# A change to a kernel

A Trainium2 kernel in Tile for eight cores. Each change is traced through the code before it is run; then its result is given, and at the end why.

## The inputs

From the reference program:

~~~python
kernel_name = 'mk_xattn_ffn_d1_seqx_r4_768578'
~~~

The reference program's inputs, by name, type and shape, before any split over the cores:

~~~text
x: bfloat16 [4, 512, 256]
ctx_1024: bfloat16 [4, 512, 256]
L0_xattn_Wq: bfloat16 [256, 256]
L0_xattn_bq: bfloat16 [256]
L0_xattn_Wk: bfloat16 [256, 256]
L0_xattn_bk: bfloat16 [256]
L0_xattn_Wv: bfloat16 [256, 256]
L0_xattn_bv: bfloat16 [256]
L0_xattn_Wo: bfloat16 [256, 256]
L0_xattn_bo: bfloat16 [256]
L0_ffn_norm_w: bfloat16 [256]
L0_ffn_wq: bfloat16 [256, 2048]
L0_ffn_keys: bfloat16 [8, 64, 2, 128]
L0_ffn_expert_down: bfloat16 [4096, 256]
L0_ffn_expert_up: bfloat16 [4096, 256]
~~~

## The kernel

This version passes the check below.

~~~python
import concourse.bass as bass
import concourse.tile as tile
from concourse import mybir
from concourse.masks import make_identity
dt = mybir.dt
A = mybir.AluOpType
AF = mybir.ActivationFunctionType
F32, F32R, BF16, F16, I32 = dt.float32, dt.float32r, dt.bfloat16, dt.float16, dt.int32
AX = mybir.AxisListType
EPS = 1e-5
SHIFT = 4.0
REC_MIN, REC_MAX = 1.0 / 60000, 20.0
SPLIT = (32, 0, 16, 0, 32, 0, 32, 16)
R8 = ("core_a", "core_b", "hbm")
def input_shard_spec():
    return {
        "x": (("core_a", "core_b"), "hbm", None),
        "ctx_1024": (("core_a", "core_b"), None, None),
        "L0_ffn_wq": (None, R8),
        "L0_ffn_keys": (R8, None, None, None),
        "L0_ffn_expert_down": (R8, None),
    }
def kernel(tc, ins, outs):
    nc = tc.nc
    with tc.sbuf_pool(name="cst", bufs=1) as cst, tc.sbuf_pool(name="wk", bufs=2) as wk, tc.psum_pool(
        name="ps", bufs=1
    ) as pp:
        with tc.manual_schedule():
            unsafe = body(tc, ins, outs, cst, wk, pp, False)
        with tc.If(unsafe > 0):
            with tc.manual_schedule():
                body(tc, ins, outs, cst, wk, pp, True)
def body(tc, ins, outs, cst, wk, pp, safe):
    nc = tc.nc
    V, S, G, T = nc.vector, nc.scalar, nc.gpsimd, nc.tensor
    x_in = ins["x"][0]
    c_in = ins["ctx_1024"][0]
    GROUPS = [list(range(8))]
    def sb(name, shape, d=BF16, tag=None):
        return cst.tile(shape, d, name=name, **({"tag": tag} if tag else {}))
    def pbig(name="big"):
        return pp.tile([128, 1024], F32, name=name, tag="big", bufs=2)
    def pone(d=F32, n=512):
        return pp.tile([128, n], d, name="one", tag="one", bufs=3)
    def pacc(name):
        return pp.tile([128, 512], F32, name=name, tag="acc", bufs=1)
    xs = sb("xs", [128, 2, 256])
    cs = sb("cs", [128, 4, 256])
    w_k, w_q, w_v, w_o = (sb(n, [128, 2, 256]) for n in ("w_k", "w_q", "w_v", "w_o"))
    rows = sb("rows", [4, 256])
    borow = sb("borow", [1, 256])
    nwb = sb("nwb", [128, 256])
    wq2 = sb("wq2", [128, 2, 256])
    keys = sb("keys", [64, 256])
    dn = sb("dn", [128, 4, 256])
    up = sb("up", [128, 32, 256])
    def ld(eng, t, src):
        eng.dma_start(out=t, in_=src)
    def wsrc(n):
        return ins[n].rearrange("(k p) n -> p k n", p=128)
    ld(nc.sync, xs[:], x_in.rearrange("(n p) d -> p n d", p=128))
    ld(nc.scalar, w_q[:], wsrc("L0_xattn_Wq"))
    ld(nc.sync, cs[:], c_in.rearrange("(n p) d -> p n d", p=128))
    ld(nc.sync, w_k[:], wsrc("L0_xattn_Wk"))
    for i, n in enumerate(("L0_xattn_bq", "L0_xattn_bk", "L0_xattn_bv", "L0_ffn_norm_w")):
        ld(nc.sync, rows[i : i + 1, :], ins[n][:].unsqueeze(0))
    ld(nc.sync, w_v[:], wsrc("L0_xattn_Wv"))
    ld(nc.sync, keys[:], ins["L0_ffn_keys"].rearrange("h n p d -> (h n) (p d)"))
    ld(nc.sync, wq2[:], wsrc("L0_ffn_wq"))
    ld(nc.sync, w_o[:], wsrc("L0_xattn_Wo"))
    ld(nc.sync, borow[:], ins["L0_xattn_bo"][:].unsqueeze(0))
    ld(nc.sync, dn[:], ins["L0_ffn_expert_down"].rearrange("(a b) d -> b a d", b=128))
    ld(nc.sync, nwb[:], ins["L0_ffn_norm_w"][:].unsqueeze(0).broadcast_to([128, 256]))
    usrc = ins["L0_ffn_expert_up"].rearrange("(j p) d -> p j d", j=32)
    def load_up():
        for i in range(2):
            ld(nc.scalar, up[:, 16 * i : 16 * i + 16, :], usrc[:, 16 * i : 16 * i + 16, :])
    zer = sb("zer", [128, 512], BF16)
    V.memset(zer[:], 0.0)
    idb = sb("idb", [128, 128], BF16)
    make_identity(nc, idb[:])
    mhalf = sb("mhalf", [128, 2], F32)
    V.memset(mhalf[:], -0.5)
    nshift = sb("nshift", [128, 1], F32)
    V.memset(nshift[:], -SHIFT)
    m0 = sb("m0", [128, 8], F32)
    V.memset(m0[:], 1.0)
    avg = sb("avg", [128, 128], BF16)
    V.memset(avg[:], -1.0 / 256)
    idf = sb("idf", [128, 128], F32)
    make_identity(nc, idf[:])
    def warm(k):
        ps = pone()
        for _ in range(k):
            T.matmul(ps[:], zer[:, 0:128], zer[:], start=True, stop=True)
    warm(4)
    xmv = sb("xmv", [128, 2, 2], F32)
    xve = sb("xve", [128, 2], F32)
    xrs = sb("xrs", [128, 2], F32)
    xT = sb("xT", [128, 2, 256])
    xps = pone(BF16, 1024)
    for n in range(2):
        for k in range(2):
            T.transpose(xps[:, 256 * k + 128 * n : 256 * k + 128 * n + 128], xs[:, n, 128 * k : 128 * k + 128], idb[:])
    for n in range(2):
        st = wk.tile([128, 6], F32, name="st")
        V.bn_stats(st[:], xs[:, n, :])
        V.bn_aggr(xmv[:, n, :], st[:])
        if n == 0:
            V.tensor_copy(xT[:].rearrange("p k t -> p (k t)"), xps[:, 0:512])
    V.tensor_scalar(xve[:], xmv[:, :, 1], EPS, None, A.add)
    G.tensor_tensor(xrs[:], xve[:], mhalf[:], A.pow)
    msk = sb("msk", [128, 8], F32)
    G.affine_select(out=m0[:], in_=m0[:], pattern=[[-16, 8]], compare_op=A.is_ge, fill=0.0, base=0, channel_multiplier=1)
    G.affine_select(out=msk[:], in_=m0[:], pattern=[[16, 8]], compare_op=A.is_ge, fill=0.0, base=15, channel_multiplier=-1)
    vaug = sb("vaug", [128, 4, 16, 17], F16)
    G.memset(vaug[:], 1.0)
    qp = pbig("qp")
    qp1 = pacc("qp1")
    for dst, lhs in (
        (qp[:, 0:256], [avg[:], avg[:]]),
        (qp[:, 256:512], [xT[:, k, 0:128] for k in range(2)]),
        (qp1[:, 0:256], [xT[:, k, 128:256] for k in range(2)]),
    ):
        for k in range(2):
            T.matmul(dst, lhs[k], w_q[:, k, :], start=(k == 0), stop=(k == 1))
    cT = sb("cT", [128, 2, 512], tag="ev0")
    for k in range(2):
        ps = pone(BF16, 1024)
        for n in range(4):
            T.transpose(ps[:, 128 * n : 128 * n + 128], cs[:, n, 128 * k : 128 * k + 128], idb[:])
        S.copy(cT[:, k, :], ps[:, 0:512])
    bcol = sb("bcol", [128, 2, 4], F32)
    bps = pone(BF16, 1024)
    for g in range(2):
        T.transpose(bps[:, 4 * g : 4 * g + 4], rows[:, 128 * g : 128 * g + 128], idb[:4, :4])
    kT = sb("kT", [128, 2, 512], F32R, tag="ev1")
    qbd = sb("qbd", [128, 2, 2, 8, 128], F32R, tag="sh4")
    qT = sb("qT", [128, 2, 128], F32)
    xsum = sb("xsum", [128, 2], F32)
    wmean = sb("wmean", [128, 256], F32)
    qrow = wk.tile([128, 2, 256], F32, name="qrow", tag="gs", bufs=3)
    def kproj(g):
        ps = pone()
        for k in range(2):
            T.matmul(ps[:], w_k[:, k, 128 * g : 128 * g + 128], cT[:, k, :], start=(k == 0), stop=(k == 1))
        S.activation(kT[:, g, :], ps[:], AF.Identity, bias=bcol[:, g, 1:2])
    V.tensor_scalar(xsum[:], xmv[:, :, 0], 256.0, None, A.mult)
    V.tensor_copy(wmean[:], qp[:, 0:256])
    def qnorm(n):
        V.scalar_tensor_tensor(
            qrow[:, n, :], wmean[:], xsum[:, n : n + 1], qp1[:, 0:256] if n else qp[:, 256:512], A.mult, A.add
        )
        V.tensor_scalar(qrow[:, n, :], qrow[:, n, :], xrs[:, n : n + 1], None, A.mult)
        ps = pone()
        for g in range(2):
            T.transpose(ps[:, 128 * g : 128 * g + 128], qrow[:, n, 128 * g : 128 * g + 128], idf[:])
        return ps
    qt0 = qnorm(0)
    V.tensor_copy(bcol[:], bps[:, 0:8].rearrange("p (g f) -> p g f", g=2))
    kproj(0)
    kproj(1)
    for g in range(2):
        for hf in range(2):
            V.scalar_tensor_tensor(
                qbd[:, 0, g, 4 * hf : 4 * hf + 4],
                qt0[:, 128 * g : 128 * g + 128].unsqueeze(1).broadcast_to([128, 4, 128]),
                bcol[:, g, 0:1],
                msk[:, 4 * hf : 4 * hf + 4].unsqueeze(2).broadcast_to([128, 4, 128]),
                A.add,
                A.mult,
            )
    def qbd1():
        qt1 = qnorm(1)
        for g in range(2):
            V.tensor_scalar(qT[:, g, :], qt1[:, 128 * g : 128 * g + 128], bcol[:, g, 0:1], None, A.add)
            G.tensor_tensor(
                qbd[:, 1, g],
                qT[:, g, :].unsqueeze(1).broadcast_to([128, 8, 128]),
                msk[:].unsqueeze(2).broadcast_to([128, 8, 128]),
                A.mult,
            )
    iop = sb("iop", [128, 128, 4], BF16)
    iok = sb("iok", [128, 64], I32)
    Ps = {}
    ops = {}
    def block(b):
        if safe:
            return
        n, g, kb = b // 8, b // 4 % 2, b % 4
        if b % 4 == 0:
            Ps[n, g] = wk.tile([128, 4, 8, 128], F16, name="P", bufs=4)
        ps = pbig()
        for hf in range(2):
            T.matmul(
                ps[:, 512 * hf : 512 * hf + 512],
                kT[:, g, 128 * kb : 128 * kb + 128],
                qbd[:, n, g, 4 * hf : 4 * hf + 4, :],
                start=True,
                stop=True,
            )
        S.activation(Ps[n, g][:, kb].rearrange("p h t -> p (h t)"), ps[:], AF.Exp, bias=nshift[:], scale=0.25)
    def rowmax_attention(n):
        ops[n] = pacc("ops")
        buf = wk.tile([128, 4096], F16, name="P", tag="P", bufs=4)
        idh, pq, pt = buf[:, 0:128], buf[:, 512:1024], buf[:, 1024:1536]
        V.tensor_copy(idh, idb[:])
        mx = wk.tile([128, 1], F32, name="mx")
        for hh in range(16):
            g, h = hh // 8, hh % 8
            ps = pbig()
            T.matmul(ps[:, 0:512], qbd[:, n, g, h, :], kT[:, g, :], start=True, stop=True)
            V.tensor_reduce(mx[:], ps[:, 0:512], AX.X, A.max)
            V.tensor_scalar(mx[:], mx[:], -0.25, None, A.mult)
            S.activation(pq, ps[:, 0:512], AF.Exp, bias=mx[:], scale=0.25)
            tp = pp.tile([128, 2048], F16, name="big", tag="big", bufs=2)
            for kb in range(4):
                T.transpose(tp[:, 128 * kb : 128 * kb + 128], pq[:, 128 * kb : 128 * kb + 128], idh)
            V.tensor_copy(pt, tp[:, 0:512])
            for kb in range(4):
                T.matmul(
                    ops[n][:, 17 * hh : 17 * hh + 17], pt[:, 128 * kb : 128 * kb + 128], vaug[:, kb, hh, :], start=(kb == 0), stop=(kb == 3)
                )
    def pv(n, g, h0=0, h1=8):
        if safe:
            if g == 1:
                rowmax_attention(n)
            return
        if n not in ops:
            ops[n] = pacc("ops")
        for h in range(h0, h1):
            hh = 8 * g + h
            for kb in range(4):
                T.matmul(ops[n][:, 17 * hh : 17 * hh + 17], Ps[n, g][:, kb, h, :], vaug[:, kb, hh, :], start=(kb == 0), stop=(kb == 3))
    def values(n):
        ps = pone()
        for k in range(2):
            T.matmul(ps[:, 0:256], cT[:, k, 128 * n : 128 * n + 128], w_v[:, k, :], start=(k == 0), stop=(k == 1))
        V.tensor_copy(vaug[:, n, :, 0:16], ps[:, 0:256].rearrange("p (h d) -> p h d", h=16))
    wqT = sb("wqT", [128, 2, 2, 128])
    kyT = sb("kyT", [128, 2, 64])
    wpay = sb("wpay", [128, 2, 256])
    ew = sb("ew", [128, 8, 2, 2, 2, 64], tag="sh7")
    def fold1():
        ps = pone(BF16, 1024)
        for p in range(2):
            for k in range(2):
                i = 2 * p + k
                T.transpose(ps[:, 128 * i : 128 * i + 128], wq2[:, k, 128 * p : 128 * p + 128], idb[:])
            T.transpose(ps[:, 512 + 64 * p : 576 + 64 * p], keys[:, 128 * p : 128 * p + 128], idb[:64, :64])
        V.tensor_copy(kyT[:].rearrange("d p n -> d (p n)"), ps[:, 512:640])
        V.tensor_copy(wqT[:].rearrange("d p k e -> d (p k e)"), ps[:, 0:512])
    def fold2():
        ps = pone()
        for k in range(2):
            for p in range(2):
                i = 2 * k + p
                T.matmul(ps[:, 64 * i : 64 * i + 64], wqT[:, p, k, :], kyT[:, p, :], start=True, stop=True)
        for k in range(2):
            sl = slice(128 * k, 128 * k + 128)
            V.tensor_scalar(wpay[:, 0, sl], ps[:, sl], bcol[:, k, 3:4], None, A.mult)
            V.scalar_tensor_tensor(wpay[:, 1, sl], ps[:, sl], bcol[:, k, 3:4], wpay[:, 0, sl], A.mult, A.subtract)
        dst = ew[:].rearrange("q r a k p n -> q r (a k p n)")
        src = wpay[:].rearrange("q a f -> q (a f)")
        with tc.collective(replica_groups=GROUPS, shared_outs=[dst], sems=1) as cc:
            (recv,) = cc.sems
            cc.remote_dma_broadcast_einops(dst, src, remote_sem=recv, repeat="R p f -> S p R f")
            cc.wait_inc(recv, 16, acquire=[dst])
    dpay = sb("dpay", [128, 2, 4, 128])
    ed = sb("ed", [128, 8, 2, 4, 128])
    def down1():
        ps = pone(BF16, 1024)
        for k in range(2):
            for a in range(4):
                i = 4 * k + a
                T.transpose(ps[:, 128 * i : 128 * i + 128], dn[:, a, 128 * k : 128 * k + 128], idb[:])
        return ps
    def down2(ps):
        V.tensor_copy(dpay[:].rearrange("d k j p -> d (k j p)"), ps[:])
        dst = ed[:].rearrange("q r k j p -> q r (k j p)")
        src = dpay[:].rearrange("q k j p -> q (k j p)")
        with tc.collective(replica_groups=GROUPS, shared_outs=[dst], sems=1) as cc:
            (recv,) = cc.sems
            cc.remote_dma_broadcast_einops(dst, src, remote_sem=recv, repeat="R p f -> S p R f")
            cc.wait_inc(recv, 16, acquire=[dst])
    wor = sb("wor", [128, 2, 257], F32R)
    wm = sb("wm", [128, 2], F32)
    xc = sb("xc", [128, 2, 256], F32)
    bvr = sb("bvr", [128, 2, 128])
    ones = sb("ones", [1, 128])
    V.memset(ones[:], 1.0)
    bb = sb("bb", [128, 256], F32)
    def bias(dst, start, stop):
        T.matmul(dst, ones[:], borow[:], start=start, stop=False)
        for k in range(2):
            T.matmul(dst, bvr[:, k, :], w_o[:, k, :], start=False, stop=stop and k == 1)
    def base(n, dst):
        T.matmul(dst, idb[:], xs[:, n, :], start=True, stop=False)
        bias(dst, False, False)
    def prep_o():
        G.tensor_copy(wor[:, :, 0:256], w_o[:])
        V.tensor_reduce(wm[:], w_o[:], AX.X, A.add)
        V.tensor_scalar(wor[:, :, 256], wm[:], 1.0 / 256, None, A.mult)
    xb = wk.tile([128, 2, 256], F32, name="xb", tag="gs", bufs=3)
    def center1():
        ps = pone()
        bias(ps[:, 0:256], True, True)
        V.tensor_copy(bb[:], ps[:, 0:256])
        for n in range(2):
            G.tensor_tensor(xb[:, n, :], xs[:, n, :], bb[:], A.add)
    def center2():
        mvs = []
        for n in range(2):
            st = wk.tile([128, 6], F32, name="st")
            V.bn_stats(st[:], xb[:, n, :])
            mv = wk.tile([128, 2], F32, name="mv")
            mvs.append(mv)
            V.bn_aggr(mv[:], st[:])
        for n in range(2):
            G.tensor_tensor(xc[:, n, :], xb[:, n, :], mvs[n][:, 0:1].broadcast_to([128, 256]), A.subtract)
    xnTb = sb("xnTb", [128, 2, 256], BF16)
    yhT = sb("yhT", [128, 2, 2, 128])
    ylT = sb("ylT", [128, 2, 2, 128])
    comb = sb("comb", [128, 2], F32)
    wsc = sb("wsc", [128, 2], F32)
    s89 = sb("s89", [128, 2], F32)
    V.memset(s89[:], 8.0 / 9)
    for c in range(8):
        if SPLIT[c]:
            t0 = 32 * (c % 4)
            V.memset(s89[t0 : t0 + SPLIT[c], c // 4 : c // 4 + 1], 1.0)
    pqc = sb("pqc", [128, 32, 128])
    dcol = sb("dcol", [128, 8, 128])
    oT = sb("oT", [128, 2, 2, 128], F32R)
    pks = {}
    decs = {}
    recs = sb("recs", [128, 2, 16], F32)
    flag = sb("flag", [128, 4], F32)
    def range_check():
        V.tensor_reduce(flag[:, 0:1], recs[:].rearrange("p n h -> p (n h)"), AX.X, A.max)
        V.tensor_reduce(flag[:, 1:2], recs[:].rearrange("p n h -> p (n h)"), AX.X, A.min)
        V.tensor_scalar(flag[:, 2:3], flag[:, 0:1], REC_MAX, None, A.is_gt)
        V.scalar_tensor_tensor(flag[:, 3:4], flag[:, 1:2], REC_MIN, flag[:, 2:3], A.is_lt, A.add)
    def chain(n):
        ov = ops[n][:, 0:272].rearrange("p (h e) -> p h e", e=17)
        rec = recs[:, n, :]
        V.reciprocal(rec, ov[:, :, 16])
        o = wk.tile([128, 256], F32, name="o")
        V.tensor_tensor(
            o[:].rearrange("p (h d) -> p h d", h=16), ov[:, :, 0:16], rec.unsqueeze(2).broadcast_to([128, 16, 16]), A.mult
        )
        ps = pone()
        for k in range(2):
            T.transpose(ps[:, 128 * k : 128 * k + 128], o[:, 128 * k : 128 * k + 128], idf[:])
        yield
        V.tensor_copy(oT[:, n].rearrange("p k t -> p (k t)"), ps[:, 0:256])
        pa = pone()
        for k in range(2):
            T.matmul(pa[:, 0:257], oT[:, n, k, :], wor[:, k, :], start=(k == 0), stop=(k == 1))
        yield
        y = wk.tile([128, 256], F32, name="y")
        V.scalar_tensor_tensor(y[:], pa[:, 0:256], pa[:, 256:257], xc[:, n, :], A.subtract, A.add)
        pt = pone()
        for k in range(2):
            T.transpose(pt[:, 128 * k : 128 * k + 128], y[:, 128 * k : 128 * k + 128], idf[:])
        yield
        ptv = pt[:, 0:256].rearrange("p (k t) -> p k t", k=2)
        V.tensor_copy(yhT[:, n], ptv)
        V.tensor_tensor(ylT[:, n], ptv, yhT[:, n], A.subtract)
        pk = pks[n] = wk.tile([128, 16, 64], F32, name="pk")
        sps = []
        for p in range(2):
            sp = pone()
            sps.append(sp)
            i = 0
            for t, hl in ((yhT, 0), (yhT, 1), (ylT, 0)):
                for k in range(2):
                    T.matmul(sp[:], t[:, n, k, :], ew[:, :, hl, k, p, :], start=(i == 0), stop=(i == 5))
                    i += 1
            if p == 0:
                yield
        st = wk.tile([128, 6], F32, name="st")
        V.bn_stats(st[:], y[:])
        mv = wk.tile([128, 2], F32, name="mv")
        V.bn_aggr(mv[:], st[:])
        rs = wk.tile([128, 1], F32, name="rs")
        V.tensor_scalar(rs[:], mv[:, 1:2], 1.0 + EPS, EPS * EPS, A.mult, A.add)
        G.tensor_tensor(comb[:, n : n + 1], rs[:], mhalf[:, 0:1], A.pow)
        G.tensor_tensor(wsc[:, n : n + 1], comb[:, n : n + 1], s89[:, n : n + 1], A.mult)
        yn = wk.tile([128, 256], F32, name="yn", bufs=1)
        G.tensor_tensor(yn[:], y[:], comb[:, n : n + 1].broadcast_to([128, 256]), A.mult)
        yb = wk.tile([128, 256], BF16, name="yb")
        G.tensor_tensor(yb[:], yn[:], nwb[:], A.mult)
        yield
        for p in range(2):
            if p:
                yield
            V.scalar_tensor_tensor(
                pk[:, 8 * p : 8 * p + 8, :].bitcast(I32),
                sps[p][:].rearrange("p (a b) -> p a b", b=64).bitcast(I32),
                -64,
                iok[:].unsqueeze(1).broadcast_to([128, 8, 64]),
                A.bitwise_and,
                A.bitwise_or,
            )
        yield
        pt = pone(BF16, 1024)
        for k in range(2):
            T.transpose(pt[:, 128 * k : 128 * k + 128], yb[:, 128 * k : 128 * k + 128], idb[:])
        S.copy(xnTb[:, :, 128 * n : 128 * n + 128], pt[:, 0:256].rearrange("p (k t) -> p k t", k=2))
        yield
    dTs = {}
    def route(n):
        pk = pks[n]
        v = wk.tile([128, 16, 16], F32, name="v")
        def top16(dst, src, tmp, i0, cnt):
            for i in range(cnt):
                V.max(dst[:, i0 + i, 0:8], src[:, i0 + i, :])
            for i in range(cnt):
                V.match_replace(tmp[:, i, :], dst[:, i0 + i, 0:8], src[:, i0 + i, :], -3.0e38)
            for i in range(cnt):
                V.max(dst[:, i0 + i, 8:16], tmp[:, i, :])
        for i0 in range(0, 16, 2):
            if i0 % 4 == 0:
                pk2 = wk.tile([128, 4, 64], F32, name="pk2", bufs=1)
            top16(v, pk, pk2[:, i0 % 4 : i0 % 4 + 2, :], i0, 2)
            yield
        v1 = v[:, 0:8, :]
        v2 = v[:, 8:16, :]
        lb = wk.tile([128, 5, 8], F32, name="lb")
        i1 = wk.tile([128, 8, 16], I32, name="i1")
        i2 = wk.tile([128, 8, 16], I32, name="i2")
        c0 = wk.tile([128, 8], F32, name="c0")
        c1 = wk.tile([128, 8], F32, name="c1")
        c = wk.tile([128, 8], F32, name="c")
        u = wk.tile([128, 8, 16], F32, name="u")
        sm = wk.tile([128, 8, 62], F32, name="sm", bufs=1)
        ei = wk.tile([128, 8, 62], I32, name="ei", bufs=1)
        sp = wk.tile([128, 8, 62], F32, name="sp", bufs=1)
        sls = []
        off = 0
        for a0, na, nb in ((0, 2, 16), (2, 2, 5), (4, 4, 3), (8, 8, 1)):
            sls.append((slice(off, off + na * nb), a0, na, nb))
            off += na * nb
        def pairs(dst, x, y, g, op):
            sl, a0, na, nb = sls[g]
            shp = [128, 8, na, nb]
            V.tensor_tensor(
                dst[:, :, sl].rearrange("p h (a b) -> p h a b", a=na),
                x[:, :, a0 : a0 + na].unsqueeze(3).broadcast_to(shp),
                y[:, :, 0:nb].unsqueeze(2).broadcast_to(shp),
                op,
            )
        for i, (a, b) in enumerate(((3, 3), (15, 0), (0, 15), (7, 1), (1, 7))):
            V.tensor_tensor(lb[:, i, :], v1[:, :, a], v2[:, :, b], A.add)
        V.tensor_scalar(i1[:], v1.bitcast(I32), 63, 6, A.bitwise_and, A.logical_shift_left)
        V.tensor_reduce(c0[:], lb[:].rearrange("p i h -> p h i"), AX.X, A.max)
        V.tensor_scalar(i2[:], v2.bitcast(I32), 63, None, A.bitwise_and)
        V.tensor_scalar(c1[:], c0[:], 65.0 / 64, None, A.mult)
        pairs(ei, i1, i2, 3, A.bitwise_or)
        V.scalar_tensor_tensor(c[:], c0[:], 63.0 / 64, c1[:], A.mult, A.min)
        pairs(ei, i1, i2, 2, A.bitwise_or)
        V.tensor_tensor(u[:], v1, c[:].unsqueeze(2).broadcast_to([128, 8, 16]), A.subtract)
        pairs(ei, i1, i2, 1, A.bitwise_or)
        yield
        pairs(sm, u, v2, 0, A.add)
        for g in (3, 2, 1):
            pairs(sm, u, v2, g, A.add)
        pairs(ei, i1, i2, 0, A.bitwise_or)
        yield
        w = wk.tile([128, 8, 16], F32, name="w")
        for hh in range(2):
            hs = slice(4 * hh, 4 * hh + 4)
            V.scalar_tensor_tensor(
                sp[:, hs, :].rearrange("p a b -> p (a b)").bitcast(I32),
                sm[:, hs, :].rearrange("p a b -> p (a b)").bitcast(I32),
                -4096,
                ei[:, hs, :].rearrange("p a b -> p (a b)"),
                A.bitwise_and,
                A.bitwise_or,
            )
        yield
        for h0 in (0, 4):
            sp2 = wk.tile([128, 4, 62], F32, name="sp2", bufs=1)
            top16(w, sp, sp2, h0, 4)
            yield
        dec = decs[n] = wk.tile([128, 3, 128], BF16, name="dec")
        di = wk.tile([128, 2, 128], I32, name="di", bufs=1)
        ws = wk.tile([128, 8, 16], F32, name="ws")
        wf = w[:].rearrange("p h k -> p (h k)")
        V.tensor_scalar(di[:, 0, :], wf.bitcast(I32), 127, None, A.bitwise_and)
        V.tensor_scalar(di[:, 1, :], wf.bitcast(I32), 0xF80, 7, A.bitwise_and, A.logical_shift_right)
        V.tensor_tensor(ws[:], w[:], c[:].unsqueeze(2).broadcast_to([128, 8, 16]), A.add)
        V.tensor_copy(dec[:, 0:2, :], di[:])
        V.tensor_scalar(dec[:, 2, :], ws[:].rearrange("p h k -> p (h k)"), 0.0, wsc[:, n : n + 1], A.max, A.mult)
        ps = pone(BF16, 1024)
        dTs[n] = dT = wk.tile([128, 3, 128], BF16, name="dT")
        for i in (0, 1, 2):
            T.transpose(ps[:, 128 * i : 128 * i + 128], dec[:, i, :], idb[:])
        V.tensor_copy(dT[:].rearrange("p a b -> p (a b)"), ps[:, 0:384])
        yield
    gel = sb("gel", [128, 256, 32], BF16, tag="sh4")
    hid = sb("hid", [128, 256, 32], BF16, tag="sh7")
    def hidden(n):
        ts = slice(128 * n, 128 * n + 128)
        for j in range(0, 32, 8):
            ps = pbig("H")
            for i in range(8):
                for k in range(2):
                    T.matmul(
                        ps[:, 128 * i : 128 * i + 128], ed[:, (j + i) // 4, k, i % 4, :], xnTb[:, k, ts], start=(k == 0), stop=(k == 1)
                    )
            S.activation(gel[:, ts, j : j + 8].rearrange("p t j -> p j t"), ps[:].rearrange("p (j t) -> p j t", j=8), AF.Gelu)
            yield
    AB = {}
    def wrow(c, mul=G):
        n, ts = c // 4, slice(32 * (c % 4), 32 * (c % 4) + 32)
        Boh = wk.tile([128, 8, 32, 4], BF16, name="Boh", bufs=4)
        V.tensor_tensor(Boh[:], iop[:, 0:32, :].unsqueeze(1).broadcast_to([128, 8, 32, 4]), col(n, ts, 1, 32), A.is_equal)
        Bw = wk.tile([128, 8, 32, 4], BF16, name="Bw", bufs=4)
        mul.tensor_tensor(Bw[:], Boh[:], col(n, ts, 2, 32), A.mult)
        Aoh = wk.tile([128, 4096], BF16, name="Aoh", tag="P", bufs=4)
        gs = wk.tile([128, 32, 32], BF16, name="gs", bufs=3)
        AB[c] = (Aoh, Bw, gs)
    def col(n, ts, i, m):
        d = dTs[n][:, i, ts].rearrange("p (a b) -> p a b", b=4)
        return d.unsqueeze(2).broadcast_to([128, d.shape[1], m, 4])
    def acol(c, t):
        m = SPLIT[c]
        Aoh = AB[c][0]
        if t < m:
            return Aoh[:, 0 : 128 * m].rearrange("p (a q b) -> p a q b", q=128, b=4)[:, t // 4, :, t % 4]
        return Aoh[:, 128 * t : 128 * t + 128]
    def onehot_dve(c):
        n, t0, m = c // 4, 32 * (c % 4), SPLIT[c]
        V.tensor_tensor(
            AB[c][0][:, 0 : 128 * m].rearrange("p (a q b) -> p a q b", q=128, b=4),
            iop[:].unsqueeze(1).broadcast_to([128, m // 4, 128, 4]),
            col(n, slice(t0, t0 + m), 0, 128),
            A.is_equal,
        )
    def dcols(c, eng):
        n, t0 = c // 4, 32 * (c % 4)
        (eng.copy if eng is S else eng.tensor_copy)(dcol[0:32, c, :], decs[n][t0 : t0 + 32, 0, :])
    def onehot_act(c):
        d = dcol[:, c, :]
        for i in range(SPLIT[c], 32, 8):
            ps = pbig("pq")
            for f in range(2):
                t = i + 4 * f
                T.matmul(ps[:, 512 * f : 512 * f + 512], d, pqc[:, t : t + 4, :], start=True, stop=True)
            S.activation(AB[c][0][:, 128 * i : 128 * i + 1024], ps[:], AF.Derivative_Erf, scale=16.0)
            yield
    def gates(c):
        Bw, gs = AB[c][1:]
        gps = pbig("G")
        for t in range(32):
            T.matmul(gps[:, 32 * t : 32 * t + 32], acol(c, t), Bw[:, t // 4, :, t % 4], start=True, stop=True)
        S.copy(gs[:].rearrange("p t j -> p (t j)"), gps[:])
    def gates_last(c):
        Bw, gs = AB[c][1:]
        gps = pbig("G")
        for t in range(32):
            T.matmul(gps[:, 32 * t : 32 * t + 32], acol(c, t), Bw[:, t // 4, :, t % 4], start=True, stop=True)
            if t == 15:
                S.copy(gs[:, 0:16, :].rearrange("p t j -> p (t j)"), gps[:, 0:512])
        gmul(c, V, 0, 16)
        hs = slice(32 * c + 16, 32 * c + 32)
        V.tensor_tensor(hid[:, hs, :], gps[:, 512:1024].rearrange("p (t j) -> p t j", j=32), gel[:, hs, :], A.mult)
    def gmul(c, mul, t0=0, m=32):
        hs = slice(32 * c + t0, 32 * c + t0 + m)
        mul.tensor_tensor(hid[:, hs, :], AB[c][2][:, t0 : t0 + m, :], gel[:, hs, :], A.mult)
    accs, everys = {}, {}
    cnt = sb("cnt", [1, 1], I32)
    poT = sb("poT", [128, 2, 128])
    V.memset(poT[:], 0.0)
    def residual(n):
        acc = accs[n] = pone() if n else pacc("acc")
        base(n, acc[:, 0:256])
        for k in range(2):
            T.matmul(acc[:, 0:256], oT[:, n, k, :], wor[:, k, 0:256], start=False, stop=False)
    def experts(n, m):
        for j in range(32):
            T.matmul(
                accs[n][0:m, 0:256], hid[:, 128 * n : 128 * n + m, j], up[:, j, :], start=False, stop=(m == 128 and j == 31)
            )
            if j % 8 == 7:
                yield
    def experts_t(n, a):
        po = pacc("po")
        for k in range(2):
            for j in range(32):
                T.matmul(
                    po[:, 128 * k + a : 128 * k + 128],
                    up[:, j, 128 * k : 128 * k + 128],
                    hid[:, 128 * n + a : 128 * n + 128, j],
                    start=(j == 0),
                    stop=(j == 31),
                )
            V.tensor_copy(poT[:, k, a:128], po[:, 128 * k + a : 128 * k + 128])
        for k in range(2):
            T.matmul(accs[n][:, 128 * k : 128 * k + 128], poT[:, k, :], idb[:], start=False, stop=(k == 1))
    def finish(n, eng):
        acc = accs[n]
        m = 256 if n else 257
        fin = wk.tile([128, m], BF16, name=f"fin{n}", bufs=1)
        cp = eng.copy if eng is S else eng.tensor_copy
        cp(fin[:, 0:256], acc[:, 0:256])
        if n == 0:
            cp(fin[:, 256:257], flag[:, 3:4])
        every = everys[n] = sb(f"every{n}", [128, 8, m], tag=f"ev{n}")
        with tc.collective(replica_groups=GROUPS, shared_outs=[every[:]], sems=1) as cc:
            (recv,) = cc.sems
            cc.remote_dma_broadcast_einops(every[:], fin[:], remote_sem=recv, repeat="R p f -> S p R f")
            cc.wait_inc(recv, 16, acquire=[every[:]])
        dst = outs[0].rearrange("b s d -> (b s) d").rearrange("(r n p) d -> n p r d", r=8, n=2)
        nc.sync.dma_start(out=dst[n], in_=every[:, :, 0:256])
    def count_flags():
        G.memset(flag[:, 1:2], 1.0)
        V.tensor_reduce(flag[:, 0:1], everys[0][:, :, 256], AX.X, A.max)
        ps = pone()
        T.matmul(ps[0:1, 0:1], flag[:, 0:1], flag[:, 1:2], start=True, stop=True)
        V.tensor_copy(cnt[:], ps[0:1, 0:1])
    def adv(g, k=1):
        for _ in range(k):
            next(g, None)
    G.iota(iop[:], [[1, 128], [0, 4]], base=0, channel_multiplier=0, allow_small_or_imprecise_dtypes=True)
    G.iota(iok[:], [[1, 64]], base=0, channel_multiplier=0)
    G.tensor_copy(bvr[:], bcol[:, :, 2:3].broadcast_to([128, 2, 128]))
    block(0)
    block(1)
    block(2)
    qbd1()
    block(3)
    values(0)
    values(1)
    block(4)
    values(2)
    values(3)
    block(5)
    fold1()
    block(6)
    fold2()
    pv(0, 0, 0, 4)
    block(7)
    pv(0, 0, 4, 8)
    center1()
    block(8)
    prep_o()
    center2()
    pv(0, 1)
    block(9)
    dps = down1()
    c0, c1 = chain(0), chain(1)
    adv(c0)
    down2(dps)
    block(10)
    adv(c0)
    block(11)
    adv(c0)
    block(12)
    adv(c0)
    block(13)
    adv(c0)
    block(14)
    r0, r1 = route(0), route(1)
    h0, h1 = hidden(0), hidden(1)
    adv(c0)
    adv(r0, 2)
    pv(1, 0)
    block(15)
    adv(c0)
    load_up()
    adv(r0, 1)
    pv(1, 1)
    adv(c0)
    G.memset(dcol[:], 0.0)
    G.memset(dcol[32:33], 1.0)
    G.tensor_copy(pqc[:], idb[:, 0:32].unsqueeze(2).broadcast_to([128, 32, 128]))
    G.iota(pqc[32:33], [[0, 32], [-1, 128]], base=0, channel_multiplier=0, allow_small_or_imprecise_dtypes=True)
    adv(r0, 1)
    adv(c1)
    adv(h0)
    adv(r0, 1)
    adv(c1)
    adv(h0)
    adv(r0, 2)
    adv(c1)
    adv(h0)
    adv(r0)
    adv(c1, 2)
    adv(h0)
    adv(r0, 2)
    adv(c1, 2)
    adv(r0, 1)
    adv(c1)
    adv(h1, 9)
    if not safe:
        range_check()
    else:
        V.memset(flag[:], 0.0)
    adv(r0, 100)
    a1, a2, a3, a5, a7 = (onehot_act(c) for c in (1, 2, 3, 5, 7))
    dcols(1, S)
    wrow(0)
    wrow(1)
    dcols(2, G)
    dcols(3, G)
    adv(a1, 9)
    onehot_dve(0)
    wrow(2)
    onehot_dve(2)
    wrow(3)
    gates(0)
    gmul(0, G)
    adv(a2, 1)
    gates(1)
    adv(a2, 9)
    gmul(1, G)
    adv(r1, 4)
    adv(a3, 2)
    gates(2)
    adv(a3, 9)
    gmul(2, G)
    gates(3)
    residual(0)
    x0, x1 = experts(0, 128), experts(1, 64)
    adv(r1, 6)
    gmul(3, V)
    adv(x0, 3)
    adv(r1, 100)
    dcols(5, S)
    dcols(7, S)
    wrow(4)
    onehot_dve(4)
    wrow(5, V)
    adv(a5, 1)
    adv(x0, 9)
    finish(0, S)
    adv(a5, 9)
    wrow(6)
    gates(4)
    onehot_dve(6)
    wrow(7, V)
    gates(5)
    gmul(4, G)
    adv(a7, 9)
    onehot_dve(7)
    gmul(5, V)
    gates(6)
    gmul(6, V)
    residual(1)
    adv(x1, 2)
    gates_last(7)
    adv(x1, 9)
    experts_t(1, 64)
    finish(1, V)
    if safe:
        return None
    count_flags()
    return nc.values_load(cnt[:], min_val=0, max_val=256)
~~~

## The check

Each version is built for the chip and then run in the instruction-level simulator with its race detector on. The run must end, and the outputs must be finite and agree with the reference within bounds. A version can fail by a data race, a semaphore race, a deadlock, NaN or inf, wrong values, a read of memory that it has not written, or a refusal by the build. The simulator fills memory that was never written with NaN and refuses most reads of bytes that still belong to an earlier tile. Tile gives a tile its slot at its first write; tiles of one tag take their slots in the order in which the code first writes them, while other ready work may be reordered; a deadlock over slots is found when the kernel is built.

## Change 1, to the kernel above

~~~diff
--- before.py
+++ after.py
@@ -290,13 +290,10 @@
     ones = sb("ones", [1, 128])
     V.memset(ones[:], 1.0)
     bb = sb("bb", [128, 256], F32)
-    def bias(dst, start, stop):
-        T.matmul(dst, ones[:], borow[:], start=start, stop=False)
-        for k in range(2):
-            T.matmul(dst, bvr[:, k, :], w_o[:, k, :], start=False, stop=stop and k == 1)
-    def base(n, dst):
-        T.matmul(dst, idb[:], xs[:, n, :], start=True, stop=False)
-        bias(dst, False, False)
+    def bias(dst, start, stop, m=128):
+        T.matmul(dst, ones[:, 0:m], borow[:], start=start, stop=False)
+        for k in range(2):
+            T.matmul(dst, bvr[:, k, 0:m], w_o[:, k, :], start=False, stop=stop and k == 1)
     def prep_o():
         G.tensor_copy(wor[:, :, 0:256], w_o[:])
         V.tensor_reduce(wm[:], w_o[:], AX.X, A.add)
@@ -308,16 +305,12 @@
         V.tensor_copy(bb[:], ps[:, 0:256])
         for n in range(2):
             G.tensor_tensor(xb[:, n, :], xs[:, n, :], bb[:], A.add)
-    def center2():
-        mvs = []
-        for n in range(2):
-            st = wk.tile([128, 6], F32, name="st")
-            V.bn_stats(st[:], xb[:, n, :])
-            mv = wk.tile([128, 2], F32, name="mv")
-            mvs.append(mv)
-            V.bn_aggr(mv[:], st[:])
-        for n in range(2):
-            G.tensor_tensor(xc[:, n, :], xb[:, n, :], mvs[n][:, 0:1].broadcast_to([128, 256]), A.subtract)
+    def center2(n):
+        st = wk.tile([128, 6], F32, name="st")
+        V.bn_stats(st[:], xb[:, n, :])
+        mv = wk.tile([128, 2], F32, name="mv")
+        V.bn_aggr(mv[:], st[:])
+        G.tensor_tensor(xc[:, n, :], xb[:, n, :], mv[:, 0:1].broadcast_to([128, 256]), A.subtract)
     xnTb = sb("xnTb", [128, 2, 256], BF16)
     yhT = sb("yhT", [128, 2, 2, 128])
     ylT = sb("ylT", [128, 2, 2, 128])
@@ -353,7 +346,8 @@
         for k in range(2):
             T.transpose(ps[:, 128 * k : 128 * k + 128], o[:, 128 * k : 128 * k + 128], idf[:])
         yield
-        V.tensor_copy(oT[:, n].rearrange("p k t -> p (k t)"), ps[:, 0:256])
+        cp = S.copy if n else V.tensor_copy
+        cp(oT[:, n].rearrange("p k t -> p (k t)"), ps[:, 0:256])
         pa = pone()
         for k in range(2):
             T.matmul(pa[:, 0:257], oT[:, n, k, :], wor[:, k, :], start=(k == 0), stop=(k == 1))
@@ -365,7 +359,7 @@
             T.transpose(pt[:, 128 * k : 128 * k + 128], y[:, 128 * k : 128 * k + 128], idf[:])
         yield
         ptv = pt[:, 0:256].rearrange("p (k t) -> p k t", k=2)
-        V.tensor_copy(yhT[:, n], ptv)
+        cp(yhT[:, n], ptv)
         V.tensor_tensor(ylT[:, n], ptv, yhT[:, n], A.subtract)
         pk = pks[n] = wk.tile([128, 16, 64], F32, name="pk")
         sps = []
@@ -442,31 +436,30 @@
         for a0, na, nb in ((0, 2, 16), (2, 2, 5), (4, 4, 3), (8, 8, 1)):
             sls.append((slice(off, off + na * nb), a0, na, nb))
             off += na * nb
-        def pairs(dst, x, y, g, op):
+        def pairs(dst, x, y, g, op, eng=V):
             sl, a0, na, nb = sls[g]
             shp = [128, 8, na, nb]
-            V.tensor_tensor(
+            eng.tensor_tensor(
                 dst[:, :, sl].rearrange("p h (a b) -> p h a b", a=na),
                 x[:, :, a0 : a0 + na].unsqueeze(3).broadcast_to(shp),
                 y[:, :, 0:nb].unsqueeze(2).broadcast_to(shp),
                 op,
             )
+        V.tensor_scalar(i1[:], v1.bitcast(I32), 63, 6, A.bitwise_and, A.logical_shift_left)
+        V.tensor_scalar(i2[:], v2.bitcast(I32), 63, None, A.bitwise_and)
         for i, (a, b) in enumerate(((3, 3), (15, 0), (0, 15), (7, 1), (1, 7))):
             V.tensor_tensor(lb[:, i, :], v1[:, :, a], v2[:, :, b], A.add)
-        V.tensor_scalar(i1[:], v1.bitcast(I32), 63, 6, A.bitwise_and, A.logical_shift_left)
+        pairs(ei, i1, i2, 0, A.add, G)
+        pairs(ei, i1, i2, 3, A.bitwise_or)
         V.tensor_reduce(c0[:], lb[:].rearrange("p i h -> p h i"), AX.X, A.max)
-        V.tensor_scalar(i2[:], v2.bitcast(I32), 63, None, A.bitwise_and)
+        pairs(ei, i1, i2, 2, A.bitwise_or)
         V.tensor_scalar(c1[:], c0[:], 65.0 / 64, None, A.mult)
-        pairs(ei, i1, i2, 3, A.bitwise_or)
+        pairs(ei, i1, i2, 1, A.bitwise_or)
         V.scalar_tensor_tensor(c[:], c0[:], 63.0 / 64, c1[:], A.mult, A.min)
-        pairs(ei, i1, i2, 2, A.bitwise_or)
+        yield
         V.tensor_tensor(u[:], v1, c[:].unsqueeze(2).broadcast_to([128, 8, 16]), A.subtract)
-        pairs(ei, i1, i2, 1, A.bitwise_or)
-        yield
-        pairs(sm, u, v2, 0, A.add)
-        for g in (3, 2, 1):
+        for g in (3, 2, 1, 0):
             pairs(sm, u, v2, g, A.add)
-        pairs(ei, i1, i2, 0, A.bitwise_or)
         yield
         w = wk.tile([128, 8, 16], F32, name="w")
         for hh in range(2):
@@ -491,12 +484,17 @@
         V.tensor_scalar(di[:, 0, :], wf.bitcast(I32), 127, None, A.bitwise_and)
         V.tensor_scalar(di[:, 1, :], wf.bitcast(I32), 0xF80, 7, A.bitwise_and, A.logical_shift_right)
         V.tensor_tensor(ws[:], w[:], c[:].unsqueeze(2).broadcast_to([128, 8, 16]), A.add)
-        V.tensor_copy(dec[:, 0:2, :], di[:])
+        (S.copy if n else V.tensor_copy)(dec[:, 0:2, :], di[:])
         V.tensor_scalar(dec[:, 2, :], ws[:].rearrange("p h k -> p (h k)"), 0.0, wsc[:, n : n + 1], A.max, A.mult)
         ps = pone(BF16, 1024)
         dTs[n] = dT = wk.tile([128, 3, 128], BF16, name="dT")
         for i in (0, 1, 2):
             T.transpose(ps[:, 128 * i : 128 * i + 128], dec[:, i, :], idb[:])
+        if n == 0:
+            if not safe:
+                range_check()
+            else:
+                V.memset(flag[:], 0.0)
         V.tensor_copy(dT[:].rearrange("p a b -> p (a b)"), ps[:, 0:384])
         yield
     gel = sb("gel", [128, 256, 32], BF16, tag="sh4")
@@ -559,62 +557,66 @@
         S.copy(gs[:].rearrange("p t j -> p (t j)"), gps[:])
     def gates_last(c):
         Bw, gs = AB[c][1:]
-        gps = pbig("G")
-        for t in range(32):
-            T.matmul(gps[:, 32 * t : 32 * t + 32], acol(c, t), Bw[:, t // 4, :, t % 4], start=True, stop=True)
-            if t == 15:
-                S.copy(gs[:, 0:16, :].rearrange("p t j -> p (t j)"), gps[:, 0:512])
+        g1, g2 = pbig("G"), pbig("G")
+        for h, gps in enumerate((g1, g2)):
+            for i in range(16):
+                t = 16 * h + i
+                T.matmul(gps[:, 32 * i : 32 * i + 32], acol(c, t), Bw[:, t // 4, :, t % 4], start=True, stop=True)
+        S.copy(gs[:, 0:16, :].rearrange("p t j -> p (t j)"), g1[:, 0:512])
         gmul(c, V, 0, 16)
         hs = slice(32 * c + 16, 32 * c + 32)
-        V.tensor_tensor(hid[:, hs, :], gps[:, 512:1024].rearrange("p (t j) -> p t j", j=32), gel[:, hs, :], A.mult)
+        V.tensor_tensor(hid[:, hs, :], g2[:, 0:512].rearrange("p (t j) -> p t j", j=32), gel[:, hs, :], A.mult)
     def gmul(c, mul, t0=0, m=32):
         hs = slice(32 * c + t0, 32 * c + t0 + m)
         mul.tensor_tensor(hid[:, hs, :], AB[c][2][:, t0 : t0 + m, :], gel[:, hs, :], A.mult)
-    accs, everys = {}, {}
+    accs, everys, pos, fins = {}, {}, {}, {}
     cnt = sb("cnt", [1, 1], I32)
     poT = sb("poT", [128, 2, 128])
-    V.memset(poT[:], 0.0)
     def residual(n):
         acc = accs[n] = pone() if n else pacc("acc")
-        base(n, acc[:, 0:256])
+        T.matmul(acc[:, 0:256], idb[:], xs[:, n, :], start=True, stop=False)
+        bias(acc[:, 0:256], False, False)
         for k in range(2):
             T.matmul(acc[:, 0:256], oT[:, n, k, :], wor[:, k, 0:256], start=False, stop=False)
-    def experts(n, m):
+    def experts(n):
         for j in range(32):
-            T.matmul(
-                accs[n][0:m, 0:256], hid[:, 128 * n : 128 * n + m, j], up[:, j, :], start=False, stop=(m == 128 and j == 31)
-            )
+            T.matmul(accs[n][:, 0:256], hid[:, 128 * n : 128 * n + 128, j], up[:, j, :], start=False, stop=(j == 31))
             if j % 8 == 7:
                 yield
-    def experts_t(n, a):
-        po = pacc("po")
+    def experts_t(n, a, m, eng):
+        po = pos[n] = pos.get(n) or pacc("po")
+        cp = eng.copy if eng is S else eng.tensor_copy
         for k in range(2):
             for j in range(32):
                 T.matmul(
-                    po[:, 128 * k + a : 128 * k + 128],
+                    po[:, 128 * k + a : 128 * k + a + m],
                     up[:, j, 128 * k : 128 * k + 128],
-                    hid[:, 128 * n + a : 128 * n + 128, j],
+                    hid[:, 128 * n + a : 128 * n + a + m, j],
                     start=(j == 0),
                     stop=(j == 31),
                 )
-            V.tensor_copy(poT[:, k, a:128], po[:, 128 * k + a : 128 * k + 128])
-        for k in range(2):
-            T.matmul(accs[n][:, 128 * k : 128 * k + 128], poT[:, k, :], idb[:], start=False, stop=(k == 1))
-    def finish(n, eng):
-        acc = accs[n]
-        m = 256 if n else 257
-        fin = wk.tile([128, m], BF16, name=f"fin{n}", bufs=1)
+        cp(poT[:, :, a : a + m], po[:, 0:256].rearrange("p (k t) -> p k t", k=2)[:, :, a : a + m])
+    def add_t(n, a, m):
+        for k in range(2):
+            T.matmul(accs[n][a : a + m, 128 * k : 128 * k + 128], poT[:, k, a : a + m], idb[:], start=False, stop=(k == 1))
+    def finish(n, eng, a=0, m=128):
+        w = 256 if n else 257
+        if a == 0:
+            fins[n] = wk.tile([128, w], BF16, name=f"fin{n}", bufs=1)
+        fin = fins[n][a : a + m]
         cp = eng.copy if eng is S else eng.tensor_copy
-        cp(fin[:, 0:256], acc[:, 0:256])
+        cp(fin[:, 0:256], accs[n][a : a + m, 0:256])
         if n == 0:
             cp(fin[:, 256:257], flag[:, 3:4])
-        every = everys[n] = sb(f"every{n}", [128, 8, m], tag=f"ev{n}")
-        with tc.collective(replica_groups=GROUPS, shared_outs=[every[:]], sems=1) as cc:
+        if a == 0:
+            everys[n] = sb(f"every{n}", [128, 8, w], tag=f"ev{n}")
+        every = everys[n][a : a + m]
+        with tc.collective(replica_groups=GROUPS, shared_outs=[every], sems=1) as cc:
             (recv,) = cc.sems
-            cc.remote_dma_broadcast_einops(every[:], fin[:], remote_sem=recv, repeat="R p f -> S p R f")
-            cc.wait_inc(recv, 16, acquire=[every[:]])
+            cc.remote_dma_broadcast_einops(every, fin, remote_sem=recv, repeat="R p f -> S p R f")
+            cc.wait_inc(recv, 16, acquire=[every])
         dst = outs[0].rearrange("b s d -> (b s) d").rearrange("(r n p) d -> n p r d", r=8, n=2)
-        nc.sync.dma_start(out=dst[n], in_=every[:, :, 0:256])
+        nc.sync.dma_start(out=dst[n][a : a + m], in_=every[:, :, 0:256])
     def count_flags():
         G.memset(flag[:, 1:2], 1.0)
         V.tensor_reduce(flag[:, 0:1], everys[0][:, :, 256], AX.X, A.max)
@@ -640,20 +642,20 @@
     block(5)
     fold1()
     block(6)
+    center1()
     fold2()
-    pv(0, 0, 0, 4)
     block(7)
-    pv(0, 0, 4, 8)
-    center1()
+    pv(0, 0)
     block(8)
     prep_o()
-    center2()
+    center2(0)
     pv(0, 1)
     block(9)
     dps = down1()
     c0, c1 = chain(0), chain(1)
     adv(c0)
     down2(dps)
+    center2(1)
     block(10)
     adv(c0)
     block(11)
@@ -671,34 +673,32 @@
     block(15)
     adv(c0)
     load_up()
-    adv(r0, 1)
+    adv(c0)
+    adv(r0, 4)
     pv(1, 1)
-    adv(c0)
     G.memset(dcol[:], 0.0)
     G.memset(dcol[32:33], 1.0)
     G.tensor_copy(pqc[:], idb[:, 0:32].unsqueeze(2).broadcast_to([128, 32, 128]))
     G.iota(pqc[32:33], [[0, 32], [-1, 128]], base=0, channel_multiplier=0, allow_small_or_imprecise_dtypes=True)
+    adv(c1)
     adv(r0, 1)
     adv(c1)
     adv(h0)
     adv(r0, 1)
     adv(c1)
     adv(h0)
-    adv(r0, 2)
+    adv(r0, 1)
     adv(c1)
     adv(h0)
-    adv(r0)
-    adv(c1, 2)
+    adv(c1)
+    adv(r0, 1)
     adv(h0)
-    adv(r0, 2)
-    adv(c1, 2)
     adv(r0, 1)
     adv(c1)
-    adv(h1, 9)
-    if not safe:
-        range_check()
-    else:
-        V.memset(flag[:], 0.0)
+    adv(r0, 1)
+    adv(c1)
+    adv(c1)
+    adv(h1, 4)
     adv(r0, 100)
     a1, a2, a3, a5, a7 = (onehot_act(c) for c in (1, 2, 3, 5, 7))
     dcols(1, S)
@@ -724,37 +724,42 @@
     gmul(2, G)
     gates(3)
     residual(0)
-    x0, x1 = experts(0, 128), experts(1, 64)
-    adv(r1, 6)
+    residual(1)
+    x0 = experts(0)
+    adv(r1, 7)
     gmul(3, V)
     adv(x0, 3)
     adv(r1, 100)
     dcols(5, S)
-    dcols(7, S)
+    dcols(7, G)
     wrow(4)
+    wrow(5)
     onehot_dve(4)
-    wrow(5, V)
-    adv(a5, 1)
+    adv(a5, 9)
     adv(x0, 9)
     finish(0, S)
-    adv(a5, 9)
     wrow(6)
     gates(4)
     onehot_dve(6)
     wrow(7, V)
+    gmul(4, G)
+    adv(a7, 1)
     gates(5)
-    gmul(4, G)
     adv(a7, 9)
     onehot_dve(7)
     gmul(5, V)
+    warm(2)
     gates(6)
     gmul(6, V)
-    residual(1)
-    adv(x1, 2)
+    warm(1)
     gates_last(7)
-    adv(x1, 9)
-    experts_t(1, 64)
-    finish(1, V)
+    warm(1)
+    experts_t(1, 0, 64, S)
+    add_t(1, 0, 64)
+    finish(1, S, 0, 64)
+    experts_t(1, 64, 64, V)
+    add_t(1, 64, 64)
+    finish(1, V, 64, 64)
     if safe:
         return None
     count_flags()
~~~

### Trace

1. Hunks in order.
- `bias` gains `m=128`; `base` is inlined into `residual`.
- `center2` becomes per-n; tags st, mv (bufs 2), `xc`.
- `chain`: n=1 copies to `oT` and `yhT` go to S.
- `route`: `i1`/`i2` come earlier, group 0 of `ei` is a G add, a yield moves, n=1 `dec` copy goes to S, `range_check` moves in for n=0.
- `gates_last`: two "big" tiles.
- `poT` memset removed; `experts` loses m; `experts_t` is split, with `add_t` new; `finish` takes a partition range.
- Order: `center1` before `fold2`, `residual(1)` early, changed `adv` counts, three `warm` calls, n=1 tail in two halves.

2. Generator counts. `route` yields 8 + 1 + 1 + 1 + 2 + 1 = 14, as before. `adv(r0)` is called for 2, 4, then six single steps = 12; the last two fall in `adv(r0, 100)`. `chain` has 8 yields. c0: one each after `down1`, blocks 10, 11, 12, 13, 14, 15 and `load_up` = 8. c1: eight single steps. `hidden` has 4; h0 gets four steps, h1 gets 4. r1: 4 + 7 + 100. Nothing is left unfinished.

3. Does any route step read `pk` too early? c0's sixth segment writes `pk[:, 0:8]`; then `adv(r0, 2)` reads rows 0-3. Segment 7 writes rows 8-15 after block 15, then segment 8, then `adv(r0, 4)` reads rows 4-11. Writers come first in program order. `pks[1]` is set in c1's segment 4, long before the first r1 step.

4. `range_check` reads all of `recs[:, 0:2, :]`. Its call sits in r0's 14th segment, under `adv(r0, 100)`. `recs[:, 1]` is written in c1's first segment, emitted before. `flag[:, 3:4]` is next read by `finish(0, S)`, later. In safe mode the memset stands in its place. Covered.

5. `pairs(ei, i1, i2, 0, A.add, G)`: operands are int32 SBUF tiles with shape [128, 8, 2, 16]. `i1` has its low 6 bits zero (shift by 6) and `i2` is at most 63, so add equals or. The Trainium skill's GPSIMD page says an add with all three operands one 32-bit integer dtype is an exact integer add. `i1` and `i2` are both written on V just before. Groups 3, 2, 1 on V write other columns of `ei`. The reader is the `sp` operation, which waits for G under Tile. `ei` has bufs=1; r1 starts its copy after r0 ends. No cycle: G waits only on earlier V work.

6. `u` is computed after the yield from `c`, written before it; `sm` groups 3, 2, 1, 0 all follow `u`. All 62 columns of `sm` and `ei` are written: 32 + 10 + 12 + 8 = 62.

7. ScalarE copies at n=1. `oT` is F32R written by S from PSUM; `kT` is also F32R written by S, and the ScalarE may read PSUM and write SBUF. `yhT` is bf16, and `ylT` subtracts the stored `yhT` on V after it, so the high/low split is self-consistent. `dec[:, 0:2, :]` from int32 `di`: values at most 127 and 31, exact in fp32 and bf16. The skill does not list an int32 restriction for ACTIVATE input.

8. `center1` before `fold2`: reads `bvr` (G copy before block 0), `w_o`, `borow`, `ones`, `xs`; all have writers. `center2(0)` writes `xc[:, 0]` before c0's third segment; `center2(1)` after `down2`, before c1. Each `mv` is now read right after its aggregation. Tags st and mv keep two slots with in-order use.

9. `gates_last`: does taking two "big" slots block? bufs=2. Preceding users are the a7 tiles and the `gates(6)` tile, whose only readers are S activations or copies already issued. `g1` and `g2` get them once those reads end. t = 0 goes to `g1[:, 0:32]`, t = 15 to `g1[:, 480:512]`, t = 16 to `g2[:, 0:32]`, t = 31 to `g2[:, 480:512]`. S reads `g1[:, 0:512]`, V reads `g2[:, 0:512]` for tokens 240-255: right half, and separate banks.

10. Is "P" (4 slots) deadlocked by the reordering? Aoh4 is first written by `onehot_dve(4)`, Aoh5 by a5, Aoh6 by `onehot_dve(6)`, Aoh7 by `adv(a7, 1)` after `wrow(7, V)` made `AB[7]`. They replace Aoh0-3, whose readers `gates(0..3)` precede all of this on TensorE. SPLIT[7] = 16, so a7 covers t = 16..31 in two steps and `onehot_dve(7)` covers 0..15. `dcols(7, G)` copies SBUF bf16 on G, before a7. Bw and Boh at four slots behave alike.

11. "one" (3 slots): `accs[1]` now lives from `residual(1)` until the last `finish`. After it come the r1 transposes tile, `warm(2)`, `warm(1)`, `warm(1)`: four more tiles. Would the third fall on the slot of `accs[1]`? Under a strict rotation it would, and the PE would wait for a release that lies behind it in its own queue. Tile takes slots from a free pool, however, so the two other slots serve these short-lived tiles; the r1 tile ends with a V copy and the warm tiles have no reader. The closing fact is the free-pool allocation, not a printed line; this is a residual risk. "acc": ops[1], then acc 0, then po; po waits for `finish(0, S)`, already issued to S. PSUM total is unchanged: 4 + 3 + 1 banks.

12. Accumulation in `accs[1]`. `residual(1)` opens with `start=True` over 128 partitions × 256 columns, setting bits in all four quadrants. No other tile lives in that bank while it is held. `add_t(1, 0, 64)` writes partitions 0-63 with `start=False`: adds. `add_t(1, 64, 64)` does so on quadrants 2 and 3, whose bits still stand from the residual; the skill's PSUM page says `last_mm` has no effect on the bits and engine reads do not change them. Shapes: `poT[:, k, a:a+64]` is [128, 64], `idb` [128, 128], output [64, 128] starting at partition 64, a legal column position.

13. `po`: k=0 runs 32 matmuls to its end, then k=1 starts; the `start=True` there clears bits, not the finished data. One copy of both halves follows. The second call reuses the tile (`pos.get(n) or pacc("po")`; a tile object is presumed truthy) at columns 64-127 and 192-255; its first matmul waits for the S copy of the same bank. `poT` without its memset: the first call writes [0:64) for both k and `add_t` reads exactly those; the second writes [64:128). No unwritten byte is read.

14. `hid` tokens 128-191 come from `gmul(4, G)` and `gmul(5, V)`, 192-255 from `gmul(6, V)` and `gates_last`; all precede. `poT` bf16 rounding now touches tokens 128-191 too, as it already did the others.

15. `finish(1, ...)`: the first half creates `fins[1]` and `everys[1]`; the second reuses them at partitions 64-127. S reads `accs[1][0:64]` while the PE works on `po`, another bank; the later `add_t` on the `accs[1]` bank is serialised by Tile's bank tracking. Each collective has its own `sems=1`, and each waits 16 before its sync DMA. `dst[n][a : a + m]` on [p, r, d] matches [64, 8, 256]. `finish(0, S)` is the full range; `count_flags` still reads column 256 of `everys[0]`. How the broadcast helper treats 64 partitions is not printed.

16. Weighing: no certain fault was found. The riskiest new access is `add_t` at partitions 64-127 after the first half is stopped and read; it is closed by the `start=True` line of `residual(1)` spanning 128 partitions in a bank nothing else holds. Second is the long hold of `accs[1]` across the `warm` calls, closed by free-pool slots; a deadlock there is the leading alternative. The forecast is that it passes.

Verdict before the run: it passes the check (chance of passing: 75 in 100).

### Result

The version passed the check.

## Why change 1 passed

A near version deadlocked:

~~~text
concourse.bass_interp.DeadlockException: Deadlock detected!
Tile gel_1856 (needed by I-2291, InstActivation from kernel.py::506) is waiting for a slot of tag 'sh4' of pool 'cst' (bufs=1); all of that tag's slots are held by qbd_1798.
If the tiles on a line above must be live at the same time, raise bufs= for their tag or give some of them another tag.
Core 0, ins I-2300, InstActivation from kernel.py::215 deadlocked waiting for instruction I-2291, InstActivation from kernel.py::506 to start in instruction I-2300
Core 0, ins I-2302, InstMatmult from kernel.py::218 deadlocked waiting for instruction I-2300, InstActivation from kernel.py::215 to complete in instruction I-2302
[cut]
~~~

From that version to this one (the hunks that bear on the fault; 11 others are left out):

~~~diff
--- before.py
+++ after.py
@@ -669,6 +675,5 @@
     load_up()
     adv(c0)
-    adv(r0, 3)
-    adv(h0)
+    adv(r0, 4)
     pv(1, 1)
     G.memset(dcol[:], 0.0)
@@ -679,13 +684,15 @@
     adv(r0, 1)
     adv(c1)
+    adv(h0)
     adv(r0, 1)
+    adv(c1)
     adv(h0)
-    adv(c1)
     adv(r0, 1)
     adv(c1)
     adv(h0)
     adv(c1)
-    adv(r0, 2)
+    adv(r0, 1)
     adv(h0)
+    adv(r0, 1)
     adv(c1)
     adv(r0, 1)
~~~

The place that could break most easily is tag "sh4" of pool "cst" (bufs=1): `qbd` and `gel` share its one slot, so the first write of `gel` waits until the last read of `qbd`.

In the fast arm that last read is in `block(15)`. In the safe arm `block` returns at once, and `pv(n, 1)` calls `rowmax_attention(n)`, which reads `qbd[:, n, g, h, :]` for all 16 heads. `pv(1, 1)` therefore has to stand before the first `adv(h0)`, which emits the `gel` activation of `hidden`. Here `adv(r0, 4)`, `pv(1, 1)` and the first `adv(c1)` all precede it, and the starting kernel kept the same order.

The near version had `adv(h0)` directly before `pv(1, 1)`. Its message fits: the gel activation I-2291 waits for the slot held by qbd_1798. I-2300, by its line 215 the `pq` exponential of `rowmax_attention`, waits for I-2291 to start, both being activations on ScalarE, whose written order the kernel's `tc.manual_schedule()` keeps. I-2302, by its line 218 the transpose of `pq`, waits for I-2300. Later heads' reads of `qbd` lie behind that, so the slot is never freed.

The slot rule comes from the message; the order on ScalarE is that of the kernel's `tc.manual_schedule()`.

On a chip. No chip run of this version is shown, and a pass in the simulator leaves that open.

The trace in hindsight. The recounts hold: 14 yields in `route`, 8 in `chain`, 12 `adv(r0)` steps before the last call, four for h0. Yet the trace did not reach the decisive place. Steps 9, 10 and 11 examined slots of "big", "P", "one" and "acc"; tag "sh4" and the safe arm's late reads of `qbd` were not tested, so the forecast rested on an incomplete search. Step 11 leaned on free-pool slots, step 13 on a tile being truthy, and step 15 left the 64-partition broadcast open; the pass settles all three for the build and simulator only.

To carry over. When generator steps or calls are reordered in a kernel with two arms, find for each bufs=1 tag shared by two tiles the last read of the earlier tile in each arm, and check that the later tile's first write is emitted after it.
